# A change to a kernel

A Trainium2 kernel in raw Bass. Each change is traced through the code before it is run; then its result is given, and at the end why.

## The inputs

The reference program's inputs, by name, type and shape:

~~~text
x: float32 [3125, 64]
src: int32 [53125]
dst: int32 [53125]
edge_attr_8: float32 [53125, 8]
L0_gnn_Wq: float32 [64, 64]
L0_gnn_bq: float32 [64]
L0_gnn_Wk: float32 [64, 64]
L0_gnn_bk: float32 [64]
L0_gnn_Wv: float32 [64, 64]
L0_gnn_bv: float32 [64]
L0_gnn_Wo: float32 [64, 64]
L0_gnn_bo: float32 [64]
L1_gnn_W_P_w: float32 [64, 128]
L1_gnn_W_P_b: float32 [128]
L1_gnn_W_pos: float32 [1, 128]
L1_gnn_qT: float32 [2, 128, 128]
L1_gnn_kT: float32 [2, 128, 128]
L1_gnn_vT: float32 [2, 128, 128]
L1_gnn_ln_scale: float32 [2, 128]
L1_gnn_ln_bias: float32 [2, 128]
L1_gnn_inv_w: float32 [128, 64]
L1_gnn_inv_b: float32 [64]
~~~

## The kernel

This version passes the check below. Parts that the changes do not touch are left out, as marked.

~~~python
import itertools
from contextlib import ExitStack
import concourse.bass as bass
from concourse import mybir
P = 128
N = 3125
E = 53125
D0, H0 = 64, 8
DM, H1 = 128, 4
LAYERS = 2
NB = -(-N // P)
NPAD = NB * P
TG = 4
SLOTS = 4
RING = 10
LEAD = 4
HI = 32
W0P = 2 + H0
VW0 = 96
PB = 512 // VW0
NP = -(-NB // PB)
BIG = 1.0e38
CB = 4
EC = -(-E // P)
TAIL = E - (EC - 1) * P
EG = 4
NEG = EC // EG
QUAD = 4
SIZES = [1, 1, 2, 2, 3] + [QUAD] * 23 + [2, 1]
ENDS = list(itertools.accumulate(SIZES))
NQ = len(SIZES)
T = 440
NG = T // TG
BC = 8
FAR = -1000
WHOLE = 1.5 * 2 ** 23
CLAMPED = "the vector engine clamps the block numbers to the last block"
PC = EC // 4
STEPS = 3
CG = EC // EG
INV = 2
FREE = 68
HEAD = 8
AHEAD = 4
LATE = 72
LOW = 2048
C = -(-NB // CB)
OWN = [(c, range(c * CB, min(c * CB + CB, NB))) for c in range(C)]
FIRST = [OWN[C - 1]] + OWN[:C - 1]
assert (2 + AHEAD) * EG * P // 2 <= (NP - 1) * T
assert NB % CB == 1 and N % P and ENDS[-1] == NEG and NPAD - N < P
assert T * P + P > E + NB * (P - 1) and T % BC == 0 and BC % TG == 0
assert EC % 4 == 0 and PC % EG == 0 and T * (LOW - 1) < 1 << 24 and NPAD * P < LOW * LOW and T <= 512
def turned_groups(g):
    per, first = 4 * (2 * NB + 1) // STEPS // 4, 4 * NG // 4
    at = lambda n: min(CG, max(0, (n - per) * CG // (first - per - 3)))
    return range(at(g), at(g + 1))
assert turned_groups(NG - 4).stop == CG and 4 <= INV * EG // 2
assert all(m // (PC // EG) < (g + 1) * STEPS // (2 * NB + 1) for g in range(NG) for m in turned_groups(g))
def build(nc, x, src, dst, edge_attr, wq, bq, wk, bk, wv, bv, wo, bo, wp, wpb, wpos, qT, kT, vT,
          ln_scale, ln_bias, inv_w, inv_b, out):
    f32, i32, f16, bf16 = mybir.dt.float32, mybir.dt.int32, mybir.dt.float16, mybir.dt.bfloat16
    ALU = mybir.AluOpType
    ACT = mybir.ActivationFunctionType
    AX = mybir.AxisListType
    ds = bass.ds
    ctx = ExitStack()
    with ctx:
        def sb(name, shape, dt=f32):
            return ctx.enter_context(nc.sbuf_tensor(name, shape, dt))
        def dram(name, shape, dt=f32):
            return nc.dram_tensor(name, shape, dt, kind="Internal").ap()
        def sem(name):
            return ctx.enter_context(nc.semaphore(name))
        def sems(name, n):
            return [sem(f"{name}{k}") for k in range(n)]
        sorted_d = dram("sorted_d", [P * T, W0P])
        segT0_d = dram("segT0_d", [T, P], bf16)
        segT1_d = dram("segT1_d", [T, P], bf16)
        kv0_d = dram("kv0_d", [NPAD, 2 * D0])
        kv1_d = [dram(f"kv1_{l}_d", [NPAD, 2 * DM]) for l in range(LAYERS)]
        ident = sb("ident", [P, P])
        ident16 = sb("ident16", [P, P], f16)
        ones_below = sb("ones_below", [P, 2 * P])
        ones, below = ones_below[:, 0:P], ones_below[:, P:2 * P]
        above = sb("above", [P, P])
        after = sb("after", [P, P])
        iota = sb("iota", [P, P])
        iota16 = sb("iota16", [P, P], f16)
        ones16 = sb("ones16", [P, P], f16)
        node = sb("node", [P, 1])
        S0 = sb("S0", [P, T, W0P])
        rows0 = sb("rows0", [P, EC], i32)
        gate0 = sb("gate0", [P, T + 1])
        blk_bc = gate0[:, 0:T]
        seg0 = sb("seg0", [P, T])
# ... lines 97 to 106 stand in the diff
        work = sb("work", [P, 5632])
        def taker(tensor, taken):
            at = [taken]
            def take(*shape, dt=f32):
                size = 1
                for n in shape:
                    size *= n
                words = size if dt in (f32, i32) else -(-size // 2)
                ap = tensor[:, at[0]:at[0] + words]
                at[0] += words
                if dt is not f32:
                    ap = ap.bitcast(dt)[:, 0:size]
                if len(shape) == 2:
                    ap = ap.rearrange("p (a b) -> p a b", a=shape[0])
                if len(shape) == 3:
                    ap = ap.rearrange("p (a b c) -> p a b c", a=shape[0], b=shape[1])
                return ap
            return take
        take = taker(arena, 18944)
        src1, dst1 = take(EC, dt=i32), take(EC, dt=i32)
        digit_i = take(EC, dt=i32)
        khi, klo = take(EC, dt=f16), take(EC, dt=f16)
        keyc = take(EC)
        A16 = take(2, EG, HI, dt=f16)
        B16 = take(2, EG, P, dt=f16)
        AT = take(2, EG, P)[0:HI]
        diag = take(2 * EG, P, dt=f16)
        zeros16 = take(P, dt=f16)
        Hs = take(2, P + 3)[0:HI]
        more = take(2 * QUAD * EG * 3).rearrange("p (q c k) -> p q c k", q=2, k=3)
        scr, scr2 = take(2, 2, 2 * P), take(2, 2, P)
        rank, first = take(QUAD, EG), take(QUAD, EG)
        place, ratio, lane = (take(QUAD * EG) for _ in range(3))
        cnt, incl, seed = take(P)[0:HI], take(P)[0:HI], take(P)[0:HI]
        look = take(4)[0:HI]
        tiles_i = take(2, dt=i32)[0:HI, 0:1]
        tiles_f, ends0 = (take(1)[0:HI] for _ in range(2))
        ge0_all = take(T)
        ge0, klo_f = ge0_all[0:HI], ge0_all[:, 0:EC]
        step0_all = take(NP - 1, T)
        step0 = step0_all[32:33]
        near_low = step0_all.rearrange("p a b -> p (a b)")[:, 0:(2 + AHEAD) * EG * P // 2].bitcast(f16).rearrange(
            "p (b j e) -> p b j e", b=2 + AHEAD, j=EG)
        near16, low16 = near_low[:, 0:2, :, :], near_low[:, 2:2 + AHEAD, :, :]
        high16 = take(AHEAD, EG, HI, dt=f16)
        attr = work[:, P:P + EC * H0].rearrange("p (a b) -> p a b", a=EC)
        kvst = attr.rearrange("p a b -> p (a b)")[:, 0:NB * 2 * D0].rearrange("p (a b) -> p a b", a=NB)
        take = taker(arena, 0)
        hs_early, sq_early = take(NB, D0), take(NB, D0)
        take = taker(arena, FREE * TG * D0)
        blk_f = take(EC, dt=f16)
# ... lines 158 to 160 left out
        word_i = take(EC, dt=i32)
        A1 = take(NB, EC, dt=f16)
        M1 = take(NB, PC)
        place1 = take(EC, dt=i32)
        place_f = take(EC)
        ones1 = take(PC)
        digit1 = take(PC, dt=i32)
        values = arena[:, 0:T * D0].rearrange("p (t c) -> p t c", c=D0)
        segT = arena[:, T * D0:T * D0 + 256].bitcast(bf16).rearrange("p (a e) -> p a e", a=4)[0:T // 4]
        take = taker(arena, 0)
        emb = take(NB, DM)
        res = take(NB, DM)
        embT = take(2, CB * P)
        stats = take(2, CB, 6)
        moments = take(NB, 2)
        qkv = take(NB, 3 * DM)
        hs, sq = take(NB, D0), take(NB, D0)
        more_kv = [take(TG, 2 * DM) for _ in range(RING - SLOTS)]
        diff = work[:, 0:P]
        take = taker(work, 0)
        RT = take(2, TG * P)
        segb = take(4, BC * P, dt=bf16)
        prod = take(2, TG, DM)
        vw = take(3, TG, DM)
        take = taker(work, 2 * TG * P)
        bwd = take(H0 + 1, T + 2)
        take = taker(work, 2 * TG * P + 4 * BC * P // 2 + 2 * TG * DM)
        vw0 = take(2, TG, VW0)
        take = taker(work, 2 * TG * P + 4 * BC * P // 2 + 2 * TG * DM)
        lanes = take(2 * INV, EG, P, dt=f16)
        xs = sb("xs", [P, NB, D0])
        mean = sb("mean", [P, NB])
        var = sb("var", [P, NB])
        W0 = sb("W0", [D0 + 1, 3 * D0])
        Wo = sb("Wo", [D0 + 1, D0])
        Wp = sb("Wp", [D0 + 2, DM])
        W1 = sb("W1", [P, LAYERS, 3, DM])
        lns = sb("lns", [P, LAYERS])
        lnb = sb("lnb", [P, LAYERS])
        lns_bc = sb("lns_bc", [P, DM])
        lnb_bc = sb("lnb_bc", [P, DM])
        invw = sb("invw", [P, D0])
        invb = sb("invb", [P, D0])
        eps = sb("eps", [P, 1])
        kv = sb("kv", [P, SLOTS, TG, 2 * DM])
        ring = [kv[:, n, :, :] for n in range(SLOTS)] + more_kv
        kv_flat = kv[:, :, :, :].rearrange("p a b c -> p (a b c)")
        hT = kv_flat[0:D0 + 2, 0:NPAD]
        near = SLOTS * TG * 2 * D0
# ... lines 210 to 217 stand in the diff
        q0 = chunks[:, 0:NB * D0].rearrange("p (a b) -> p a b", a=NB)
        iota_t = chunks[:, NB * D0:NB * D0 + T]
        take = taker(chunks, 0)
        chunk_f, chunk_b = take(H0 + 1, NB), take(H0 + 1, NB)
        meets, whole = take(NB), take(NB)
        meets_h, whole_h = take(H0, NB), take(H0, NB)
        CH = NB * H0 // 2
        carry = take(2, 2, P)[0:CH]
        link = take(2, P)[0:CH]
        lines = work[0:CH, 0:8 * P].rearrange("p (k a e) -> p k a e", k=4, a=2)
        red = sb("red", [P, 2, TG * H0])
        wts = sb("wts", [P, 3, TG, H1])
        rden = sb("rden", [P, NB, H0])
        PS = ctx.enter_context(nc.psum_tensor("PS", [P, 8 * 512], f32))
        banks = [PS[:, n * 512:(n + 1) * 512] for n in range(8)]
        s_turn = sem("s_turn")
        s_const = sem("s_const")
        s_mask = sem("s_mask")
        s_tail = sem("s_tail")
        s_ends = sem("s_ends")
        s_attr = sem("s_attr")
        s_v = sem("s_v")
        s_key = sem("s_key")
        s_oh = sem("s_oh")
        s_ohu = sem("s_ohu")
        s_far = sem("s_far")
        s_low = sem("s_low")
        s_scan = sem("s_scan")
        s_tiles = sem("s_tiles")
        s_starts = sem("s_starts")
        s_seed = sem("s_seed")
        s_look0 = sem("s_look0")
        s_ge0 = sem("s_ge0")
        s_blk0 = sem("s_blk0")
        s_span = sem("s_span")
        s_at = sem("s_at")
        s_ats = sem("s_ats")
        s_diag = sem("s_diag")
        s_bc = sem("s_bc")
        s_look = sem("s_look")
        s_first = sem("s_first")
        s_h = sem("s_h")
# ... lines 260 to 271 left out
        s_scan1 = sem("s_scan1")
        s_place1 = sem("s_place1")
        s_ge1 = sem("s_ge1")
        s_blk1 = sem("s_blk1")
        s_row1 = sem("s_row1")
        s_lane1 = sem("s_lane1")
        s_stair = sem("s_stair")
        s_turn1 = sem("s_turn1")
        s_x = sem("s_x")
        s_w = sem("s_w")
        s_zero = sem("s_zero")
        s_var = sem("s_var")
        s_std = sem("s_std")
        s_hn = sem("s_hn")
        s_tp = sem("s_tp")
        s_ts = sem("s_ts")
        s_pj = sem("s_pj")
        s_pjs = sem("s_pjs")
        s_tab0 = sem("s_tab0")
        s_t0 = sem("s_t0")
        s_t0s = sem("s_t0s")
        s_t0d = sem("s_t0d")
        s_gate = sem("s_gate")
        s_RT0 = sem("s_RT0")
        s_qe0 = sem("s_qe0")
        s_prod0 = sem("s_prod0")
        s_red0 = sem("s_red0")
        s_lg0 = sem("s_lg0")
        s_vc = sem("s_vc")
        s_ends_l = sem("s_ends_l")
        s_line = sem("s_line")
        s_lines = sem("s_lines")
        s_link = sem("s_link")
        s_carry = sem("s_carry")
        s_carries = sem("s_carries")
        s_shift = sem("s_shift")
        s_ex = sem("s_ex")
        s_clear0 = sem("s_clear0")
        s_R0 = sem("s_R0")
        s_vw0 = sem("s_vw0")
        s_wb = sem("s_wb")
        s_sum0 = sem("s_sum0")
        s_o = sem("s_o")
# ... lines 315 to 320 stand in the diff
        s_t1s = sem("s_t1s")
        s_t1d = sem("s_t1d")
        s_eT = sem("s_eT")
        s_eTs = sem("s_eTs")
        s_en = sem("s_en")
        s_emb = sem("s_emb")
        s_pq = sem("s_pq")
        s_qkv = sem("s_qkv")
        s_tab1 = sem("s_tab1")
        s_clear = sem("s_clear")
        s_dist1 = sem("s_dist1")
        s_R1 = sem("s_R1")
        s_RT1 = sem("s_RT1")
        s_qe1 = sem("s_qe1")
        s_prod1 = sem("s_prod1")
        s_red1 = sem("s_red1")
        s_clip1 = sem("s_clip1")
        s_exp1 = sem("s_exp1")
        s_vw1 = sem("s_vw1")
        s_sum1 = sem("s_sum1")
        s_num = sem("s_num")
        s_var1 = sem("s_var1")
        s_std1 = sem("s_std1")
        s_y = sem("s_y")
        s_yT = sem("s_yT")
        s_fin = sem("s_fin")
        s_add = sem("s_add")
        s_kv0 = sems("s_kv0_", SLOTS)
        s_kv1 = sems("s_kv1_", RING)
        s_segb0 = sems("s_segb0_", 4)
        s_segb1 = sems("s_segb1_", 4)
        vcount = [0]
        def vstep(ins):
            vcount[0] += 1
            ins.then_inc(s_v, 1)
            nc.vector.wait_ge(s_v, vcount[0])
        def vlag(ins):
            vcount[0] += 1
            ins.then_inc(s_v, 1)
            nc.vector.wait_ge(s_v, vcount[0] - 1)
        def since(eng, semaphore, value):
            if value > 0:
# ... lines 363 to 366 left out
        ATP = banks[6].bitcast(f16)[0:HI, 0:EG * P].rearrange("p (j e) -> p j e", j=EG)
# ... lines 368 to 372 left out
        def loads_sync(sp):
            most = (EC - 1) * P
            sp.wait_ge(s_tail, 1)
            for to, at in ((src1, src), (dst1, dst)):
                sp.dma_start(to[:, 0:EC - 1], at[0:most].rearrange("(p t) -> p t", p=P)).then_inc(s_ends, 16)
                sp.dma_start(to[0:TAIL, EC - 1:EC], at[most:E].rearrange("(p t) -> p t", t=1)
                             ).then_inc(s_ends, 16)
            load_x(sp)
            sp.dma_start(attr[:, 0:EC - 1, :], edge_attr[0:most].rearrange("(p t) h -> p t h", p=P)
                         ).then_inc(s_attr, 16)
            sp.dma_start(attr[0:TAIL, EC - 1, :], edge_attr[most:E]).then_inc(s_attr, 16)
# ... lines 384 to 386 left out
        def sorted_sync(sp):
            sp.wait_ge(s_sc0, 16 * EC)
# ... lines 389 to 413 left out
        def payload_gpsimd(gp):
# ... lines 415 to 417 left out
            nc.gpsimd.tensor_scalar(S0[:, 0:EC, 0:1], dst1.unsqueeze(2), 1.0, None, ALU.add)
            nc.gpsimd.tensor_copy(S0[:, 0:EC, 1:2].bitcast(i32), src1.unsqueeze(2)).then_inc(s_pay, 1)
            nc.gpsimd.tensor_copy(S0[:, 0:EC - 1, 2:W0P], attr[:, 0:EC - 1, :])
            nc.gpsimd.tensor_copy(S0[0:TAIL, EC - 1, 2:W0P], attr[0:TAIL, EC - 1, :]).then_inc(s_paya, 1)
# ... lines 422 to 567 left out
        def sort_scalar(act):
# ... lines 569 to 574 left out
            def transposed(g, b):
                act.wait_ge(s_at, g + 1)
                nc.scalar.copy(AT[:, b, :, :], ATP).then_inc(s_ats, 1)
            def table(n, slot):
                act.wait_ge(s_h, n)
                nc.scalar.copy(Hs[:, slot, 0:P], H).then_inc(s_hs, 1)
# ... lines 581 to 584 left out
            for g in range(NEG):
                for k in range(EG // 2):
                    u = g * (EG // 2) + k
                    if u + 1 < EC // 2:
# ... lines 589 to 595 left out
        def scatter0_gpsimd(gp, q):
            gp.wait_ge(s_row, q + 1)
            for c in range((ENDS[q] - SIZES[q]) * EG, ENDS[q] * EG):
                n = P if c < EC - 1 else TAIL
                ahead = c + SIZES[q] * EG
                if c % 2 == 0 and ahead < EC:
# ... lines 602 to 611 left out
        def group_vector(dve):
# ... lines 613 to 617 left out
            vstep(nc.vector.tensor_scalar(back1[:, :], src1, float(NPAD), None, ALU.is_lt))
            vstep(nc.vector.scalar_tensor_tensor(place1, place_f, 1.0, back1[:, :], ALU.add, ALU.mult))
            vstep(nc.vector.tensor_scalar(word_i, place1, LOW - 1, None, ALU.bitwise_and))
            vstep(nc.vector.tensor_copy(low1[:, :], word_i))
            vstep(nc.vector.tensor_scalar(word_i, place1, LOW.bit_length() - 1, None, ALU.logical_shift_right))
            vstep(nc.vector.tensor_copy(high1[:, :], word_i))
# ... lines 624 to 641 left out
        def group_step(dve, k, n):
# ... lines 643 to 648 left out
                nc.vector.tensor_tensor_scan(M1[:, n, :], ones1, A1[:, n, cols], base1[:, n:n + 1],
                                             ALU.mult, ALU.add).then_inc(s_scan1, 1)
            elif n < 2 * NB:
                b = n - NB
                if b == 0:
                    dve.wait_ge(s_scan1, (k + 1) * NB)
                    vstep(nc.vector.tensor_copy(base1, M1[:, :, PC - 1]))
                nc.vector.tensor_tensor(M1[:, b, :], M1[:, b, :], A1[:, b, cols], ALU.mult).then_inc(s_place1, 1)
            else:
                dve.wait_ge(s_place1, (k + 1) * NB)
                vstep(nc.vector.tensor_reduce(place_f[:, cols], M1.rearrange("p b t -> p t b"), AX.X, ALU.add))
                vstep(nc.vector.tensor_copy(place1[:, cols], place_f[:, cols]))
                vstep(nc.vector.tensor_scalar(digit1, place1[:, cols], 7, None, ALU.logical_shift_right))
                nc.vector.tensor_scalar(back1[:, cols], digit1, -1.0, 0.5, ALU.mult, ALU.add)
                vstep(nc.vector.tensor_scalar(word_i[:, cols], place1[:, cols], P - 1, None, ALU.bitwise_and))
                nc.vector.tensor_copy(lane1[:, cols], word_i[:, cols]).then_inc(s_row1, 1)
                dve.wait_ge(s_row1, k + 1)
        def lanes_vector(dve, m):
            s = 2 * (m % INV)
            since(dve, s_turn1, m - INV + 1)
            for j in range(EG):
                c = m * EG + j
                for n, word in enumerate((low1, high1)):
                    done = nc.vector.tensor_scalar(lanes[:, s + n, j, :], iota16[:, :], lane1[:, c:c + 1],
                                                   word[:, c:c + 1], ALU.is_equal, ALU.mult)
            done.then_inc(s_lane1, 1)
        def stairs_scalar(act, m):
            act.wait_ge(s_row1, m * EG // PC + 1)
            since(act, s_turn1, m - INV + 1)
            for j in range(EG):
                c = m * EG + j
                done = nc.scalar.activation(stairs[:, m % INV, j, :], iota_t, ACT.Sign, bias=back1[:, c:c + 1])
            done.then_inc(s_stair, 1)
        STAIRS = [banks[2 + n][:, 0:T] for n in range(2)]
        def turn_tensor(pe, m):
            s = 2 * (m % INV)
            pe.wait_ge(s_lane1, m + 1)
            pe.wait_ge(s_stair, m + 1)
            for j in range(EG):
                c = m * EG + j
                for n in range(2):
                    done = nc.tensor.matmul(STAIRS[n], lanes[:, s + n, j, :], stairs[:, m % INV, j, :], start=c == 0,
# ... lines 691 to 702 stand in the diff
            vstep(done)
            vstep(nc.vector.scalar_tensor_tensor(word, words[1], float(LOW), words[0], ALU.mult, ALU.add))
            vstep(nc.vector.tensor_scalar(none, word, 0.0, float(FAR), ALU.is_equal, ALU.mult))
            vstep(nc.vector.tensor_scalar(word, word, 0.5, -1.0, ALU.mult, ALU.add))
            vstep(nc.vector.tensor_scalar(word_n, word, 0.0, None, ALU.max))
            vstep(nc.vector.tensor_scalar(S1[:, :, 0:1], word_n.unsqueeze(2), P - 1, None, ALU.bitwise_and))
# ... lines 709 to 716 stand in the diff
            nc.tensor.matmul(COUNTS, ones, tot1, start=True, stop=True)
            nc.tensor.matmul(BEFORE, above[:, :], tot1, start=True, stop=True).then_inc(s_cnt1, 1)
            pe.wait_ge(s_ge1, 1)
            nc.tensor.matmul(BLOCKS1, ones[0:NB, :], ge1, start=True, stop=True).then_inc(s_blk1, 1)
        s_g = sem("s_g")
        gcount = [0]
        def gstep(ins):
            gcount[0] += 1
            ins.then_inc(s_g, 1)
            nc.gpsimd.wait_ge(s_g, gcount[0])
        def constants_gpsimd(gp):
            kw = dict(allow_small_or_imprecise_dtypes=True)
            nc.gpsimd.memset(src1[:, EC - 1:EC], NPAD)
            nc.gpsimd.memset(dst1[:, EC - 1:EC], NPAD).then_inc(s_tail, 1)
            nc.gpsimd.memset(xs[:, NB - 1:NB, :], 0.0).then_inc(s_zero, 1)
            nc.gpsimd.iota(diff, [[1, P]], base=0, channel_multiplier=-1, **kw)
            nc.gpsimd.iota(iota[:, :], [[1, P]], base=0, channel_multiplier=0, **kw)
            nc.gpsimd.iota(iota16[:, :], [[1, P]], base=0, channel_multiplier=0, **kw)
            nc.gpsimd.iota(iota_t, [[1, T]], base=0, channel_multiplier=0, **kw).then_inc(s_const, 1)
            nc.gpsimd.memset(eps[:, :], 1e-6).then_inc(s_zero, 1)
            gp.wait_ge(s_key, 1)
            gstep(nc.gpsimd.memset(S0[:, :, :], 0.0))
            nc.gpsimd.memset(S0[:, :, 0:1], float(FAR)).then_inc(s_pat, 1)
        def constants_vector(dve):
            nc.vector.memset(ones, 1.0)
            nc.vector.memset(ones16[:, :], 1.0)
            nc.vector.memset(zeros16, 0.0)
            dve.wait_ge(s_const, 1)
            nc.vector.tensor_scalar(ident[:, :], diff, 0.0, None, ALU.is_equal)
            nc.vector.tensor_scalar(ident16[:, :], diff, 0.0, None, ALU.is_equal)
            nc.vector.tensor_scalar(below[:, :], diff, 0.0, None, ALU.is_lt)
            nc.vector.tensor_scalar(after[:, :], diff, 1.0, None, ALU.is_equal)
            nc.vector.tensor_scalar(node[:, :], diff[:, 0:1], -1.0, None, ALU.mult)
            nc.vector.tensor_scalar(above[:, :], diff, 0.0, None, ALU.is_gt).then_inc(s_mask, 1)
            dve.wait_ge(s_mask, 1)
        def load_weights(sp):
            def w(dst_ap, src_ap):
                sp.dma_start(dst_ap, src_ap).then_inc(s_w, 16)
                wcount[0] += 16
            rowv = lambda a: a.rearrange("(o n) -> o n", o=1)
            col = lambda a: a.rearrange("(n o) -> n o", o=1)
            for n, (m, v) in enumerate(((wq, bq), (wk, bk), (wv, bv))):
# ... lines 759 to 798 left out
        def turned_scalar(act, n):
            for c, own in OWN:
                act.wait_ge(s_tp, n * C + c + 1)
                nc.scalar.copy(hT[0:D0, c * CB * P:(own[-1] + 1) * P],
# ... lines 803 to 817 left out
        def project0_scalar(act):
            act.wait_ge(s_paya, 1)
            for b in range(NB):
                act.wait_ge(s_pj, b + 1)
                nc.scalar.copy(q0[:, b, :], banks[b % 4][:, 0:D0])
                nc.scalar.copy(kvst[:, b, :], banks[b % 4][:, D0:3 * D0]).then_inc(s_pjs, 1)
# ... lines 824 to 828 left out
        def gather0_gpsimd(gp):
            gp.wait_ge(s_tab0, 16 * C)
            gp.wait_ge(s_head, 16)
            for g in range(NG):
# ... lines 833 to 842 left out
        def seg0_vector(dve):
# ... lines 844 to 849 left out
            nc.vector.memset(gate0[:, 0:1], -BIG)
            nc.vector.memset(gate0[:, T:T + 1], -BIG)
            nc.vector.tensor_scalar(gate0[:, 1:T], gate0[:, 1:T], 2 * BIG, -BIG, ALU.mult, ALU.add).then_inc(s_gate, 1)
            dve.wait_ge(s_t0, 1)
            nc.vector.tensor_copy(segT, banks[7][0:T // 4, :].rearrange("p (a e) -> p a e", a=4)).then_inc(s_t0s, 1)
        def seg_tensor(pe, seg, ready, turned):
# ... lines 856 to 859 left out
                                           ident[:, :])
            done.then_inc(turned, 1)
        def seg0_sync(sp):
            sp.wait_ge(s_t0s, 1)
            sp.dma_start(segT0_d.rearrange("(a p) e -> p a e", a=4), segT).then_inc(s_t0d, 16)
            sp.wait_ge(s_t0d, 16)
        def spread0_sync(sp):
            for u in range(T // BC):
                since(sp, s_RT0, (u - 3) * (BC // TG))
                sp.dma_start(segb[:, u % 4, :], segT0_d[u * BC:(u + 1) * BC, :].rearrange("t e -> (t e)")
                             .partition_broadcast(P)).then_inc(s_segb0[u % 4], 16)
        def a_vector(dve):
            def one_hot_t(g):
                u = g // (BC // TG)
                dve.wait_ge(s_segb0[u % 4], 16 * (u // 4 + 1))
                since(dve, s_qe0, g - 1)
                at = (g % (BC // TG)) * TG * P
                nc.vector.tensor_scalar(RT[:, g % 2, :], segb[:, u % 4, at:at + TG * P], node[:, 0:1], None,
                                        ALU.is_equal).then_inc(s_RT0, 1)
            one_hot_t(0)
            dve.wait_ge(s_span, 1)
            load_spans()
            for g in range(NG):
                if g + 1 < NG:
                    one_hot_t(g + 1)
                dve.wait_ge(s_kv0[g % SLOTS], 16 * TG * (g // SLOTS + 1))
                dve.wait_ge(s_qe0, g + 1)
                since(dve, s_red0, g - 1)
                nc.vector.tensor_tensor(prod[:, g % 2, :, 0:D0], kv_near[:, g % SLOTS, :, 0:D0],
                                        banks[g % 2][:, 0:TG * D0].rearrange("p (j c) -> p j c", j=TG),
                                        ALU.mult).then_inc(s_prod0, 1)
                dve.wait_ge(s_prod0, g + 1)
                since(dve, s_lg0, g - 1)
                nc.vector.tensor_reduce(red[:, g % 2, :].rearrange("p (j h) -> p j h", j=TG),
                                        prod[:, g % 2, :, 0:D0].rearrange("p j (h d) -> p j h d", h=H0),
                                        AX.X, ALU.add).then_inc(s_red0, 1)
                dve.wait_ge(s_red0, g + 1)
                at = S0[:, g * TG:(g + 1) * TG, 2:W0P]
                nc.vector.scalar_tensor_tensor(
                    at, red[:, g % 2, :].rearrange("p (j h) -> p j h", j=TG), (D0 // H0) ** -0.5, at,
                    ALU.mult, ALU.add).then_inc(s_lg0, 1)
                for n in range(g * STEPS, min((g + 1) * STEPS, 4 * (2 * NB + 1))):
# ... lines 902 to 909 stand in the diff
                skip_runtime_bounds_check_because=CLAMPED)
            return got
        def a_tensor(pe):
            table = q0[:, :, :].rearrange("p b c -> p (b c)")
            for g in range(NG):
                blocks = load_tensor(blk0, g, NB - 1)
                pe.wait_ge(s_RT0, g + 1)
                since(pe, s_prod0, g - 1)
                for j in range(TG):
                    done = nc.tensor.matmul(banks[g % 2][:, j * D0:(j + 1) * D0], RT[:, g % 2, j * P:(j + 1) * P],
# ... lines 920 to 927 stand in the diff
                act.wait_ge(s_kv0[g % SLOTS], 16 * TG * (g // SLOTS + 1))
# ... lines 929 to 934 stand in the diff
            _, got = nc.values_load_multi_w_load_instructions(
                span0[0:1, 0:NB + 1], min_val=0, max_val=T, engines=[mybir.EngineType.DVE])
            places0.extend(got)
        def runs(source_f, source_b):
            for h in range(H0):
                nc.vector.tensor_tensor_scan(fwd[:, h, 1:T + 1], gate0[:, 0:T], source_f[:, h, :], -BIG, ALU.min,
                                             ALU.max)
                done = nc.vector.tensor_tensor_scan(bwd[:, h, T:0:-1], gate0[:, T:0:-1], source_b[:, h, ::-1], -BIG,
                                                    ALU.min, ALU.max)
            vstep(done)
        def max_vector(dve):
            dve.wait_ge(s_vc, NG)
            dve.wait_ge(s_gate, 1)
            dve.wait_ge(s_lg0, NG)
            for n in range(2):
                nc.vector.memset(banks[n], 0.0)
            nodes = S0[:, :, 0:1].rearrange("p t w -> p w t")
            for line in (fwd, bwd):
                nc.vector.tensor_copy(line[:, H0:H0 + 1, 1:T + 1], nodes)
                nc.vector.memset(line[:, :, 0:1], -BIG)
                nc.vector.memset(line[:, :, T + 1:T + 2], -BIG)
            runs(LGT, LGT)
            for b in range(NB):
                nc.vector.tensor_copy(chunk_f[:, :, b:b + 1], fwd[:, :, ds(places0[b + 1], 1)])
                done = nc.vector.tensor_copy(chunk_b[:, :, b:b + 1], bwd[:, :, ds(places0[b] + 1, 1)])
            done.then_inc(s_ends_l, 1)
            dve.wait_ge(s_ends_l, 1)
            vstep(nc.vector.tensor_tensor(whole, chunk_f[:, H0, :], chunk_b[:, H0, :], ALU.is_equal))
            vstep(nc.vector.tensor_scalar(whole, whole, 2 * BIG, -BIG, ALU.mult, ALU.add))
            nc.vector.tensor_copy(whole_h, whole.unsqueeze(1).to_broadcast([P, H0, NB]))
            dve.wait_ge(s_line, 1)
            vstep(nc.vector.tensor_tensor(meets, chunk_b[:, H0, :], banks[6][:, 0:NB], ALU.is_equal))
# ... lines 967 to 973 stand in the diff
                done = nc.vector.tensor_tensor_scan(last_f[:, k, :], link[:, k, :], last_f[:, k, :], -BIG,
                                                    ALU.min, ALU.max)
            vstep(done)
            nc.vector.memset(link[:, :, P - 1:P], -BIG)
            vstep(nc.vector.tensor_tensor(link[:, :, 0:P - 1], one[:, :, 0:P - 1], joined[:, :, 1:P], ALU.min))
            for k in range(2):
                done = nc.vector.tensor_tensor_scan(first_b[:, k, ::-1], link[:, k, ::-1], first_b[:, k, ::-1], -BIG,
                                                    ALU.min, ALU.max)
            vstep(done)
            nc.vector.memset(carry[:, 0, :, 0:1], -BIG)
            nc.vector.memset(carry[:, 1, :, P - 1:P], -BIG)
            nc.vector.tensor_tensor(carry[:, 0, :, 1:P], joined[:, :, 1:P], last_f[:, :, 0:P - 1], ALU.min)
            nc.vector.tensor_tensor(carry[:, 1, :, 0:P - 1], joined[:, :, 1:P], first_b[:, :, 1:P],
                                    ALU.min).then_inc(s_carry, 1)
            dve.wait_ge(s_carries, 1)
            into = banks[5][:, 0:2 * NB * H0].rearrange("p (k h b) -> p k h b", k=2, h=H0)
            for b in range(NB):
                at = fwd[:, 0:H0, ds(places0[b] + 1, 1)]
                vlag(nc.vector.tensor_tensor(at, at, into[:, 0, :, b:b + 1], ALU.max))
                at = bwd[:, 0:H0, ds(places0[b + 1], 1)]
                vlag(nc.vector.tensor_tensor(at, at, into[:, 1, :, b:b + 1], ALU.max))
            dve.wait_ge(s_v, vcount[0])
            runs(fwd[:, :, 1:T + 1], bwd[:, :, 1:T + 1])
            vstep(nc.vector.tensor_tensor(fwd[:, 0:H0, 1:T + 1], fwd[:, 0:H0, 1:T + 1],
                                          bwd[:, 0:H0, 1:T + 1], ALU.max))
            nc.vector.tensor_tensor(LGT, LGT, fwd[:, 0:H0, 1:T + 1], ALU.subtract).then_inc(s_shift, 1)
        def max_tensor(pe):
            pe.wait_ge(s_ends_l, 1)
            nc.tensor.matmul(banks[6][:, 0:NB], after[:, :], chunk_f[:, H0, :], start=True,
                             stop=True).then_inc(s_line, 1)
            def turn(bank, pair):
                for n, rows_h in enumerate(pair):
                    flat = rows_h[:, 0:H0, :].rearrange("p h b -> p (h b)")
                    for k in range(2):
                        done = nc.tensor.transpose(bank[0:CH, (n * 2 + k) * P:(n * 2 + k + 1) * P],
                                                   flat[:, k * CH:(k + 1) * CH], ident[:, :])
                return done
            turn(banks[7], (chunk_f, chunk_b)).then_inc(s_turn, 1)
            pe.wait_ge(s_link, 1)
            turn(banks[4], (whole_h, meets_h)).then_inc(s_turn, 1)
            pe.wait_ge(s_carry, 1)
            for k in range(2):
# ... lines 1016 to 1019 left out
        def max_scalar(act):
            for n in range(2):
                act.wait_ge(s_turn, n + 1)
                nc.scalar.copy(lines[:, 2 * n:2 * n + 2, :, :],
# ... lines 1024 to 1029 left out
        def b_vector(dve):
            dve.wait_ge(s_ex, 1)
            vstep(nc.vector.memset(vw0[:, :, :, D0 + H0:VW0], 0.0))
            for g in range(NG):
# ... lines 1034 to 1045 left out
        def b_scalar(act):
            for g in range(NG):
                since(act, s_sum0, g - 1)
                nc.scalar.copy(vw0[:, g % 2, :, D0:D0 + H0], S0[:, g * TG:(g + 1) * TG, 2:W0P]).then_inc(s_wb, 1)
        def b_tensor(pe):
            pe.wait_ge(s_clear0, 1)
            for g in range(NG):
# ... lines 1053 to 1062 left out
        def out0_vector(dve):
            dve.wait_ge(s_sum0, NG)
            for sums, lo, hi in PARTS:
                done = nc.vector.tensor_scalar(rden[:, lo:hi, :], sums[:, :, D0:D0 + H0], 1e-16, None, ALU.add)
# ... lines 1067 to 1069 left out
            for sums, lo, hi in PARTS:
                done = nc.vector.tensor_tensor(
                    hs[:, lo:hi, :].rearrange("p b (h d) -> p b h d", h=H0),
                    sums[:, :, 0:D0].rearrange("p b (h d) -> p b h d", h=H0),
# ... lines 1074 to 1136 left out
        def project1_scalar(act, l, c, own):
            for b in own:
                n = l * NB + b
                act.wait_ge(s_pq, n + 1)
                nc.scalar.copy(qkv[:, b, :], banks[6 + n % 2][:, 0:3 * DM]).then_inc(s_qkv, 1)
        def embed_scalar(act):
            for c, own in OWN:
# ... lines 1144 to 1147 left out
                nc.scalar.copy(embT[:, c % 2, 0:w], banks[c % 2][:, 0:w]).then_inc(s_eTs, 1)
# ... lines 1149 to 1164 left out
        def gather1_gpsimd(gp, l):
# ... lines 1166 to 1168 left out
            for g in range(NG):
                n = l * NG + g
# ... lines 1171 to 1178 left out
        def c_vector(dve, l):
            def one_hot_t(g):
                n = l * NG + g
# ... lines 1182 to 1188 left out
            def logits(g):
                n = l * NG + g
# ... lines 1191 to 1204 left out
            def weigh(g):
                n = l * NG + g
# ... lines 1207 to 1215 left out
            for g in range(NG):
                if g + 1 < NG:
                    one_hot_t(g + 1)
                if g < NG - 1:
# ... lines 1220 to 1222 left out
            logits(NG - 1)
            weigh(NG - 1)
        def c_scalar(act, l):
            def one_hot(g):
                n = l * NG + g
# ... lines 1228 to 1240 left out
            for g in range(NG):
                n = l * NG + g
                if g + 1 < NG:
# ... lines 1244 to 1248 left out
        def c_tensor(pe, l):
            blocks = [None] * 3
            def load(g):
                _, blocks[g % 3] = nc.values_load_multi_w_load_instructions(
                    blk1[:, g * TG:(g + 1) * TG], min_val=0, max_val=NB - 1, engines=[mybir.EngineType.PE],
                    skip_runtime_bounds_check_because=CLAMPED)
            def expand(g):
                n = l * NG + g
# ... lines 1257 to 1263 left out
            def sums(g):
                n = l * NG + g
# ... lines 1266 to 1277 left out
            for g in range(NG + 1):
                if g + 1 < NG:
                    load(g + 1)
                    expand(g + 1)
                if g > 0:
                    sums(g - 1)
        def post_vector(dve, l):
# ... lines 1285 to 1314 left out
            dve.wait_ge(s_sum1, (l + 1) * NG)
# ... lines 1316 to 1330 left out
        def post_scalar(act, l):
# ... lines 1332 to 1336 left out
            def features(i, c, own):
# ... lines 1338 to 1349 left out
                if l < LAYERS - 1:
                    before = sum(len(FIRST[m][1]) for m in range(i))
                    for m, b in enumerate(own):
                        n = (l + 1) * NB + before + m
                        act.wait_ge(s_pq, n + 1)
                        nc.scalar.copy(qkv[:, b, :], banks[6 + n % 2][:, 0:3 * DM]).then_inc(s_qkv, 1)
# ... lines 1356 to 1390 left out
        @block.sync
        def _(sp):
            loads_sync(sp)
            tables0_sync(sp)
            sorted_sync(sp)
            seg0_sync(sp)
            spread0_sync(sp)
            tables1_sync(sp, 0)
            seg1_sync(sp)
            spread1_sync(sp, 0, range(T // BC))
            spread1_sync(sp, 1, range(4))
            tables1_sync(sp, 1)
            spread1_sync(sp, 1, range(4, T // BC))
            for i, (c, own) in enumerate(FIRST):
                sp.wait_ge(s_add, i + 1)
                lo, hi = own[0] * P, min((own[-1] + 1) * P, N)
                if hi % P:
                    sp.dma_start(out[lo:hi], xs[0:hi - lo, own[0], :]).then_inc(s_out, 16)
                else:
                    sp.dma_start(out[lo:hi].rearrange("(b p) c -> p b c", p=P),
                                 xs[:, own[0]:own[-1] + 1, :]).then_inc(s_out, 16)
            sp.wait_ge(s_out, 16 * C)
        @block.gpsimd
        def _(gp):
            constants_gpsimd(gp)
            payload_gpsimd(gp)
            scatters_gpsimd(gp)
            gather0_gpsimd(gp)
            ones_gpsimd(gp)
            for l in range(LAYERS):
                gather1_gpsimd(gp, l)
        @block.vector
        def _(dve):
            constants_vector(dve)
            keys_vector(dve)
            sort_vector(dve)
            dve.wait_ge(s_x, 32)
            norm_vector(dve, 0, hs_early, sq_early)
            group_vector(dve)
            seg0_vector(dve)
            a_vector(dve)
            max_vector(dve)
# ... lines 1433 to 1438 stand in the diff
            embed_vector(dve)
            seg1_vector(dve)
            for l in range(LAYERS):
                clear_vector(dve, l)
                c_vector(dve, l)
                dve.wait_ge(s_xb, 1)
                post_vector(dve, l)
        @block.scalar
        def _(act):
            lows_scalar(act)
            sort_scalar(act)
            norm_scalar(act, 0)
            turned_scalar(act, 0)
            project0_scalar(act)
            a_scalar(act)
            max_scalar(act)
            b_scalar(act)
            turned_scalar(act, 1)
            norm_scalar(act, 1)
            turned_scalar(act, 2)
            embed_scalar(act)
            for l in range(LAYERS):
                c_scalar(act, l)
                post_scalar(act, l)
        @block.tensor
        def _(pe):
            pe.wait_ge(s_mask, 1)
            pe.wait_ge(s_zero, 2)
            sort_tensor(pe)
            turned_tensor(pe, 0, hs_early)
            project0_tensor(pe)
            pe.wait_ge(s_pjs, NB)
            group_tensor(pe)
            seg_tensor(pe, seg0, s_seg0, s_t0)
            a_tensor(pe)
            max_tensor(pe)
            b_tensor(pe)
            turned_tensor(pe, 1, hs)
            out_tensor(pe)
            turned_tensor(pe, 2, hs)
            embed_tensor(pe)
            pe.wait_ge(s_qkv, NB)
# ... lines 1481 to 1504 left out
~~~

## The check

Each version is built for the chip and then run in the instruction-level simulator with its race detector on. The run must end, and the outputs must be finite and agree with the reference within bounds. A version can fail by a data race, a semaphore race, a deadlock, NaN or inf, wrong values, a read of memory that it has not written, or a refusal by the build. The simulator fills memory that was never written with NaN and refuses most reads of bytes that still belong to an earlier tile.

## Change 1, to the kernel above

~~~diff
--- before.py
+++ after.py
@@ -97,10 +97,10 @@
         tiles = sb("tiles", [P, T], i32)
         blk0, off0, blk1 = tiles[0:1, :], tiles[32:33, :], tiles[64:65, :]
         span0 = sb("span0", [1, HI], i32)
-        lane1 = sb("lane1", [P, EC], f16)
-        low1 = sb("low1", [P, EC], f16)
-        high1 = sb("high1", [P, EC], f16)
-        back1 = sb("back1", [P, EC])
+        marks = sb("marks", [P, 3 * EC // 2 + EC])
+        lane1, low1, high1 = (marks[:, n * EC // 2:(n + 1) * EC // 2].bitcast(f16) for n in range(3))
+        back1 = marks[:, 3 * EC // 2:3 * EC // 2 + EC]
+        sums1 = [marks[:, n * T:(n + 1) * T] for n in range(2)]
         S1 = sb("S1", [P, T, 2], i32)
         seg1 = gate0[:, 0:T]
         arena = sb("arena", [P, T * D0 + 256])
@@ -210,8 +210,8 @@
         kv_near = kv_flat[:, 0:near].rearrange("p (a b c) -> p a b c", a=SLOTS, b=TG)
         take = taker(kv_flat, near)
         stairs = take(INV, EG, T, dt=f16)
-        take = taker(kv_flat, near)
-        turned = [take(T) for _ in range(4)]
+        take = taker(kv_flat, NPAD)
+        words1 = [take(T) for _ in range(2)]
         fwd = kv_flat[:, 0:(H0 + 1) * (T + 2)].rearrange("p (h t) -> p h t", h=H0 + 1)
         R = sb("R", [P, SLOTS, TG, P])
         chunks = R[:, :, :, :].rearrange("p a b c -> p (a b c)")
@@ -315,6 +315,7 @@
         s_rows = sem("s_rows")
         s_xb = sem("s_xb")
         s_out = sem("s_out")
+        s_sums1 = sem("s_sums1")
         s_S1 = sem("s_S1")
         s_seg1 = sem("s_seg1")
         s_t1 = sem("s_t1")
@@ -691,12 +692,9 @@
                                             stop=c == EC - 1)
             done.then_inc(s_turn1, 1)
         def turned_vector(dve):
-            dve.wait_ge(s_turn1, CG)
-            sums, words = turned[0:2], turned[2:4]
+            dve.wait_ge(s_sums1, 2)
+            sums, words = sums1, words1
             word, none, word_n = sums[0], words[0], words[1].bitcast(i32)
-            for n in range(2):
-                done = nc.vector.tensor_copy(sums[n], STAIRS[n])
-            vstep(done)
             for n in range(2):
                 nc.vector.tensor_tensor(words[n][:, 0:1], sums[n][:, 0:1], sums[n][:, T - 1:T], ALU.add)
                 done = nc.vector.tensor_tensor(words[n][:, 1:T], sums[n][:, 1:T], sums[n][:, 0:T - 1], ALU.subtract)
@@ -709,8 +707,6 @@
             vstep(nc.vector.tensor_tensor(S1[:, :, 0:1], S1[:, :, 0:1], none.unsqueeze(2), ALU.add))
             nc.vector.tensor_scalar(S1[:, :, 1:2], word_n.unsqueeze(2), 7, None,
                                     ALU.logical_shift_right).then_inc(s_S1, 1)
-            for n in range(2):
-                nc.vector.memset(banks[2 + n], 0.0)
             dve.wait_ge(s_S1, 1)
         def group_tensor(pe):
             pe.wait_ge(s_tot1, 1)
@@ -902,8 +898,6 @@
                     group_step(dve, n // (2 * NB + 1), n % (2 * NB + 1))
                 for m in turned_groups(g):
                     lanes_vector(dve, m)
-                if g == NG - 3:
-                    turned_vector(dve)
         def load_tensor(table, g, most):
             _, got = nc.values_load_multi_w_load_instructions(
                 table[:, g * TG:(g + 1) * TG], min_val=0, max_val=most, engines=[mybir.EngineType.PE],
@@ -920,8 +914,9 @@
                                             table[:, ds(blocks[j] * D0, D0)], start=True, stop=True)
                 done.then_inc(s_qe0, 1)
                 for m in turned_groups(g - 1):
-                    turn_tensor(pe, m)
-            for m in turned_groups(NG - 1):
+                    if m < CG - INV:
+                        turn_tensor(pe, m)
+            for m in range(CG - INV, CG):
                 turn_tensor(pe, m)
         def a_scalar(act):
             for g in range(NG):
@@ -929,6 +924,9 @@
                 nc.scalar.copy(values[:, g * TG:(g + 1) * TG, :], kv_near[:, g % SLOTS, :, D0:2 * D0]).then_inc(s_vc, 1)
                 for m in turned_groups(g):
                     stairs_scalar(act, m)
+            act.wait_ge(s_turn1, CG)
+            for n in range(2):
+                nc.scalar.copy(sums1[n], STAIRS[n]).then_inc(s_sums1, 1)
         LGT = S0[:, :, 2:W0P].rearrange("p t h -> p h t")
         places0 = []
         def load_spans():
@@ -967,7 +965,10 @@
             vstep(nc.vector.tensor_scalar(meets, meets, 2 * BIG, -BIG, ALU.mult, ALU.add))
             nc.vector.tensor_copy(meets_h, meets.unsqueeze(1).to_broadcast([P, H0, NB])).then_inc(s_link, 1)
             dve.wait_ge(s_lines, 2)
-            nc.vector.memset(banks[4], 0.0).then_inc(s_clear0, 1)
+            dve.wait_ge(s_sums1, 2)
+            for n in (2, 3, 4):
+                done = nc.vector.memset(banks[n], 0.0)
+            done.then_inc(s_clear0, 1)
             last_f, first_b, one, joined = (lines[:, k, :, :] for k in range(4))
             vstep(nc.vector.tensor_tensor(link, one, joined, ALU.min))
             for k in range(2):
@@ -1433,6 +1434,7 @@
             b_vector(dve)
             out0_vector(dve)
             norm_vector(dve, 1, hs, sq)
+            turned_vector(dve)
             dve.wait_ge(s_w, wcount[0])
             nc.vector.tensor_tensor(xs[:, :, :], xs[:, :, :], invb[:, :].unsqueeze(1).to_broadcast([P, NB, D0]),
                                     ALU.add).then_inc(s_xb, 1)
~~~

### Trace

1. The hunks, in order.
 - Names: `lane1`, `low1`, `high1`, `back1` become views of one tensor `marks`. `sums1` is two [P, T] views of the same words.
 - `turned` (four [P, T] at `near`) becomes `words1` (two, at word NPAD of `kv_flat`).
 - New semaphore `s_sums1`.
 - `turned_vector` no longer waits on `s_turn1` or copies `STAIRS`. It waits on `s_sums1`.
 - Its memsets of banks 2 and 3 go.
 - `a_vector` loses the call at `g == NG - 3`.
 - `a_tensor` moves the last INV turns behind its loop.
 - `a_scalar` gains a wait on `s_turn1` and two copies of banks 2 and 3 into `sums1`.
 - `max_vector` waits on `s_sums1` and clears banks 2, 3 and 4 before `s_clear0`.
 - `turned_vector` is called after `norm_vector(dve, 1, ...)`.

2. Constants. NB = 25, NPAD = 3200, EC = 416, CG = 104, NG = 110, PC = 104, INV = 2. `marks` has 3·208 + 416 = 1040 words: `lane1` 0–208, `low1` 208–416, `high1` 416–624, `back1` 624–1040. This is 4160 bytes per partition, equal to 3·832 + 1664 before, so space does not change. The f16 views hold 416 elements each. `lane1[:, c:c+1]` and `word[:, c:c+1]` are both f16, which satisfies the Trainium skill's rule (the VectorE page) that two per-partition scalars share a dtype.

3. `sums1` covers 0–440 and 440–880, over `lane1`, `low1`, `high1` and part of `back1`. Can ACT overwrite them while they are read? ACT writes after `act.wait_ge(s_turn1, CG)`. Turn 103 waits on `pe.wait_ge(s_lane1, m + 1)` and `pe.wait_ge(s_stair, m + 1)`, so the DVE readers in `lanes_vector` and the ACT readers in `stairs_scalar` have finished. This closes. The copies are f32 reads of PSUM into SBUF by ACT, which is legal.

4. `words1` lies at 3200–4080 of `kv_flat`, whose length is 4·4·256 = 4096. `hT` is 0–3200, so a late `turned_vector` does not touch it. `fwd` runs to 9·442 = 3978 and overlaps, but its last use in `max_vector` is on DVE, carries `s_shift`, and precedes on the same queue; `dve.wait_ge(s_ex, 1)` stands between. The later gather into ring slot 3 (3072–4096) has its waits left out; no finding is drawn there.

5. Group schedule. `per` = 4·51//3//4 = 17 and `first` = 110, so at(n) = (n − 17)·104//90, clamped. at(17) = 0, at(18) = 1, at(60) = 49, at(105) = 101, at(106) = 102, at(107) = 104. Hence `turned_groups(105)` = {101} and `turned_groups(106)` = {102, 103}.
 PE in iteration 106 runs turn 101. In iteration 107 it skips 102 and 103, because `m < CG - INV` is m < 102. Both run after iteration 109. Each m from 0 to 103 runs exactly once, so `s_turn1` reaches 104.

6. Does the delay deadlock? `lanes_vector(103)` at DVE g = 106 needs `s_turn1` ≥ 102, which is turns 0–101. Turn 101 is in PE iteration 106 and needs only lanes and stairs of 101, made at g = 105. `stairs_scalar(103)` needs the same 102. ACT then waits for 104 after its loop. PE provides that without waiting on anything ACT does later, since `max_tensor` comes after it. DVE's wait on `s_sums1` in `max_vector` follows `s_ends_l`, which DVE itself gives. No cycle.

7. Banks 2 and 3. Their clearing now follows `dve.wait_ge(s_sums1, 2)`, after both ACT copies. `b_tensor` waits on `s_clear0`, carried by the last of the three memsets on the in-order DVE queue. The old accumulator use keeps its zeros. This closes.

8. The removed block also held `dve.wait_ge(s_turn1, CG)` at g = 107. What did that wait protect besides the banks? It placed DVE behind every turn's reads of `stairs` and `lanes`. Those buffers:
 - `stairs`: near = 4·4·128 = 2048, size 2·4·220 = 1760 words, so 2048–3808 of `kv_flat`. Turn 102 reads slot 0 (2048–2928), turn 103 slot 1 (2928–3808).
 - `lanes`: offset 1024 + 2048 + 1024 = 4096 of `work`, size 4·4·64 = 1024 words, so 4096–5120. Turn 102 reads 4096–4608, turn 103 reads 4608–5120.

9. Who writes these words next? In `max_vector`, `fwd` is `kv_flat` 0–3978 and `bwd` is `work` 1024–5002. The loop `for line in (fwd, bwd)` first copies into row H0: `fwd` row 8 is about 3536–3978, inside turn 103's stairs. `bwd` row 8 is about 4560–5002, inside the lanes of both turns. `runs(LGT, LGT)` then writes rows 4 to 7 of `fwd`, covering the stairs from 2048 up.

10. Is DVE ordered behind turns 102 and 103 at that point? The waits ahead of it are `dve.wait_ge(s_vc, NG)`, `s_gate` and `dve.wait_ge(s_lg0, NG)`.
 - `s_vc` comes from ACT's copy of `values`. The 110th is before ACT's new `act.wait_ge(s_turn1, CG)`, and ACT has by then seen at most 102 turns through `since`.
 - `s_lg0` is DVE's own; it rests on `s_qe0` = 110, which PE gives in iteration 109, ahead of the two deferred turns.
 - The last `s_turn1` value DVE has waited for is 102, in `lanes_vector(103)`; that covers turns 0–101 only.
 - The wait on `s_sums1` stands after `dve.wait_ge(s_lines, 2)`, far below the writes. `max_tensor` follows the turns on PE, but DVE first waits on it at `s_line`, after `runs(LGT, LGT)`.
 Nothing closes the suspicion. PE reads and DVE writes on the same SBUF bytes have no order.

11. Would the accesses be near in time? After the 110th `s_qe0`, PE has 16 matmuls of 440 columns to run. DVE has a product, a reduction, one combining step and two bank memsets before the first write. The overview page of the Trainium skill says engines run in parallel and synchronize only through semaphores, so the overlap is open and wrong sums are possible too.

12. Remaining place: `turned_vector` late. It reads `sums1` after `s_sums1` = 2, writes `sums1[0]`, `words1` and S1 on DVE, and ends with `s_S1`. `seg1_vector` follows on DVE. Nothing found.

13. Weighing. The only fault found is the write-after-read pair of steps 8–10, on both `stairs`/`fwd` and `lanes`/`bwd`. It is missing on every schedule, and it comes before any wrong result could reach an output. No deadlock, space or operand fault was found. The forecast is that the race detector reports DVE's first `fwd` or `bwd` writes in `max_vector` against PE's turns 102 and 103.

Verdict before the run: it fails with a data race (chance of passing: 5 in 100).

### Result

The version failed with a data race.

~~~text
RaceCondition: Single-core race (core 0)
WRITE(kv) without proper synchronization with prior op READ(kv) which is PE instruction #3204, but this WRITE is only synchronized with PE instructions through #3190.
Prior Instruction I-30774 :  PE Matmult out=[dt.float32@PS_set+1536:[[4096, 128], [1, 440]]] in=[dt.float16@kv_set+6736:[[8192, 128], [1, 440]], dt.float16@work_set+9984:[[11264, 128], [1, 128]]] start_tensor_calc=False stop_tensor_calc=False tile_size=(128, 128) tile_position=(0, 0) 
Current Instruction I-12218 : DVE TensorCopy out=[dt.float32@kv_set+3537:[[4096, 128], [1, 440]]] in=[dt.float32@S0_set:[[4400, 128], [10, 440]]] 
~~~

## Trying a fix

Steps 8-10 found it. The DVE TensorCopy writing `kv` at 3537 is `fwd` row `H0`; PE #3204, ordered only through #3190, reads `stairs` slot 1 in turn 103. DVE needs `s_turn1` at `CG` before the shared row copies; that also covers `lanes`/`bwd`.

~~~diff
--- before.py
+++ after.py
@@ -943,4 +943,5 @@
         def max_vector(dve):
             dve.wait_ge(s_vc, NG)
+            dve.wait_ge(s_turn1, CG)
             dve.wait_ge(s_gate, 1)
             dve.wait_ge(s_lg0, NG)
~~~

The last of 104 increments follows turn 103's reads, so both the `fwd` and `bwd` writes come after `stairs` and `lanes`. PE reaches 104 using lanes and stairs already produced, before `max_tensor`, so no wait cycle appears. Space and counts stay unchanged. The remaining risk is the late `words1` and S1 use behind left-out gather and table waits, which the first race may have hidden; a pass is likely. Chance of passing: 86 in 100.

The patched version passed the check.

The run confirms that the added wait closes the reported race, and the check found no second fault behind it; the patched version was not run on a chip. In the message it is DVE's write that is ordered only behind PE instructions through #3190, not PE #3204 as the try words it. The patch cures the fault and keeps the whole change. It gives up the overlap of turns 102 and 103 with the clearing of banks 0 and 1. The same wait directly before `for line in (fwd, bwd)` would keep that overlap and stand ahead of the same writes; that placement was not run.

## Why change 1 failed

The deciding rule, that engines synchronize only through semaphores, is in the Trainium skill's overview. Before the change, the early `dve.wait_ge(s_turn1, CG)` stood in `turned_vector`, called at `g == NG - 3`, and protected the `fwd` and `bwd` writes behind the last reads of `stairs` and `lanes`. A chip could read overwritten operands too; not run.

The trace in hindsight. The forecast was right, by the true cause. Steps 8 to 10 decided it: the removed wait, the overlap, and DVE's last `s_turn1` value of 102.

One false detail, step 9: row 8 at 3536–3978 is called "inside turn 103's stairs". Those end at 3808, so only 3537–3807 of the copied words overlap. The hazard is unchanged.

The 16 matmuls of step 11 agree with the message's PE numbers. The `bwd`/`lanes` pair of step 9 is not in the message; the patched version orders it with the same wait.

Step 4 left the later ring gather open because its waits are left out. The patched version's pass settles that, the late `turned_vector` and the bank clearing for the simulator only. The wrong sums of step 11 are not run.

To carry over. When a change deletes or moves a wait, list every buffer whose accesses that wait ordered, with all that is aliased to it, and check that the next writer of each is still ordered after the last reader, including work deferred past the loop.
